# A change to a kernel

A Trainium2 kernel in raw Bass. Each change is traced through the code before it is run; then its result is given, and at the end why.

## The inputs

From the reference program:

~~~python
kernel_name = 'mk_adaln_d2_jaxref_r8_0af8b9'
~~~

The reference program's inputs, by name, type and shape:

~~~text
L0_attn_x: float32 [4, 1024, 128]
L0_attn_qkv_w: float32 [128, 384]
L0_attn_qkv_b: float32 [384]
L0_attn_out_w: float32 [128, 128]
L0_attn_out_b: float32 [128]
L0_attn_proj: float32 [16, 8, 64]
L0_ffn_Wr: float32 [128, 64]
L0_ffn_br: float32 [64]
L0_ffn_Wup: float32 [64, 128, 32]
L0_ffn_bup: float32 [64, 32]
L0_ffn_Wgate: float32 [64, 128, 32]
L0_ffn_bgate: float32 [64, 32]
L0_ffn_Wdown: float32 [64, 32, 128]
L0_ffn_bdown: float32 [64, 128]
L0_c: float32 [4, 128]
L0_wmod: float32 [128, 768]
L1_attn_W_qkv: float32 [384, 128]
L1_attn_W_out: float32 [128, 128]
L1_attn_b_out: float32 [128]
L1_ffn_w_gate: float32 [352, 128]
L1_ffn_w_up: float32 [352, 128]
L1_ffn_w_down: float32 [128, 352]
L1_c: float32 [4, 128]
L1_wmod: float32 [128, 768]
~~~

## The kernel

This version passes the check below. Parts that the changes do not touch are left out, as marked.

~~~python
from contextlib import ExitStack
import concourse.bass as bass
from concourse import mybir
F32 = mybir.dt.float32
# ... lines 5 to 10 stand in the diff
ds = bass.ds
P = 128
NB = 4
L = 1024
T = NB * L
ST = 512
NC = L // P
WS = 64.0
NH, HD, MF = 16, 8, 64
E, HH = 64, 32
GS, NG = 64, T // 64
BUDGET = NG * 16
EBLK = E * HH // P
FS = 32768.0
LN_EPS = 1e-5
FIRST = 1
I_FF = 352
NBLK = [128, 128, 96]
QW = 6 * P + I_FF
class Chain:
    def __init__(self, eng, sem, turn=None, per=0, first=0):
        self.eng, self.sem, self.turn, self.per, self.n, self.first = eng, sem, turn, per, 0, first
    def __call__(self, ins):
        self.n += 1
        ins.then_inc(self.sem, 1)
        base = 0 if self.turn is None else self.turn * self.per
        self.eng.wait_ge(self.sem, base + self.first + self.n)
# ... lines 38 to 47 left out
def fp4_scales(nc, step, src, n, w):
    sc, rc = w["sc"][:, 0:n // 16], w["rc"][:, 0:n // 16]
    mx = w.get("mx", sc)
    step(nc.vector.tensor_reduce(mx, blocks(src), AX.X, ALU.max, apply_absolute_value=True))
    step(nc.vector.scalar_tensor_tensor(sc, mx, 1.0 / 6.0, w["tiny"][:, 0:n // 16], ALU.mult, ALU.max))
    return nc.vector.reciprocal(rc, sc)
def fp4_divide(nc, src, n, w):
    return nc.vector.scalar_tensor_tensor(blocks(w["xn"][:, 0:n]), blocks(src), 1.0 - 2.0 ** -24,
                                          by_block(w["rc"][:, 0:n // 16]), ALU.mult, ALU.mult)
def fp4_normalise(nc, step, src, n, w):
    step(fp4_scales(nc, step, src, n, w))
    return fp4_divide(nc, src, n, w)
NORMALISE_STEPS = 3
def fp4_grid(nc, step, n, w):
# ... lines 62 to 64 left out
    return nc.vector.tensor_tensor(xn, xn, m, ALU.add)
GRID_STEPS = 2
def fp4_scale(nc, step, dst, n, w):
    xn = w["xn"][:, 0:n]
    step(nc.vector.tensor_tensor(xn, xn, w["m"][:, 0:n], ALU.subtract))
    return nc.vector.tensor_tensor(blocks(dst), blocks(xn), by_block(w["sc"][:, 0:n // 16]), ALU.mult)
SCALE_STEPS = 1
def fp4_quant(nc, step, src, dst, n, w):
    step(fp4_normalise(nc, step, src, n, w))
    step(fp4_grid(nc, step, n, w))
    return fp4_scale(nc, step, dst, n, w)
def program(nc, x, qkv_w, qkv_b, out_w, out_b, proj, Wr, br, Wup, bup, Wgate, bgate, Wdown, bdown,
# ... lines 77 to 81 left out
    with ctx:
        def sb(name, shape, dt=F32):
            return ctx.enter_context(nc.sbuf_tensor(name, shape, dt))
        def scoped(stage, kept=()):
            taken = []
            def stand(dma=(), ahead=()):
                engines = (nc.sync, nc.scalar, nc.vector, nc.gpsimd)
                for i, h in enumerate(taken + list(ahead)):
                    engines[i % len(engines)].sem_inc(h, 16 if h in dma else FIRST)
                nc.all_engine_barrier()
            def clear():
                nums = sorted(h.num for h in taken + list(kept))
                runs = [n for n in nums if n - 1 not in nums]
                for first in runs:
                    last = next(n for n in nums if n >= first and n + 1 not in nums)
                    nc.gpsimd.sem_clear(range(first, last + 1))
                nc.all_engine_barrier()
            def sem(name):
                taken.append(stage.enter_context(nc.semaphore(name)))
# ... lines 101 to 103 left out
        banks = ctx.enter_context(nc.psum_tensor("bank", [P, 8, ST], F32))
# ... lines 105 to 126 left out
        RS = sb("RS", [P, T // 2])
        keys = sb("keys", [P, T // 2])
# ... lines 129 to 142 left out
        s_ahead = {n: ctx.enter_context(nc.semaphore("ahead_" + n)) for n in ("wzero", "preset", "wq", "ew", "wg")}
        n_ahead = dict.fromkeys(("wq", "ew", "wg"), 16)
        v1 = ahead.enter_context(nc.sbuf_tensor("v1", [P, 2, 2, 4, NH, 32], F32))
        wq_n, wu_f, wg_f = RS[:, 0:QW], keys[:], F2f[:]
        with ExitStack() as tmp:
            sem, stand = scoped(tmp)
            def tb(name, shape, dt=F32):
                return tmp.enter_context(nc.sbuf_tensor("prep_" + name, shape, dt))
            NU = T // ST
# ... lines 152 to 154 left out
            xin = tb("xin", [P, NU, 4, P])
            sq = [tb(f"sq{i}", [P, ST]) for i in range(2)]
            rs, hf = ([tb(f"{n}{i}", [P, ST]) for i in range(4)] for n in ("rs", "hf"))
            xn = [tb(f"xn{i}", [P, ST]) for i in range(NU)]
# ... lines 159 to 162 left out
            s_x = [sem(f"prep_x{i}") for i in range(NU)]
# ... lines 164 to 171 left out
            with nc.allow_non_contiguous_dma("small transposed weights"), nc.Block() as block:
                @block.sync
                def _(sp):
                    def load(which, dst, src):
                        sp.dma_start(dst, src).then_inc(s_[which], 16)
# ... lines 177 to 191 left out
                    def load_ahead(which, dst, src):
                        sp.dma_start(dst, src).then_inc(s_ahead[which], 16)
                        n_ahead[which] += 16
                    sp.wait_ge(s_x[NU - 1], 32)
                    sp.wait_ge(s_ahead["wzero"], FIRST + 1)
                    for i, w in enumerate((w_gate, w_up)):
                        for k, n in enumerate(NBLK):
# ... lines 199 to 207 left out
                def _(pool):
                    step = Chain(pool, s_["const"], first=FIRST)
                    step(nc.gpsimd.memset(ident[:], 1.0))
                    step(nc.gpsimd.affine_select(out=ident[:], in_=ident[:], compare_op=ALU.is_equal, fill=0.0,
                                                 base=0, pattern=[[-1, P]], channel_multiplier=1))
# ... lines 213 to 218 left out
                    for half in range(2):
                        tri = causal[P // 2 * half:P // 2 * half + P // 2, :]
                        step(nc.gpsimd.affine_select(out=tri, in_=tri, compare_op=ALU.is_ge, fill=0.0, base=0,
                                                     pattern=[[1, P // 2]], channel_multiplier=-1))
                    step(nc.gpsimd.memset(identb[:], 1.0))
                    step(nc.gpsimd.affine_select(out=identb[:], in_=identb[:], compare_op=ALU.is_equal, fill=0.0,
                                                 base=0, pattern=[[-1, P]], channel_multiplier=1))
                    step(nc.gpsimd.memset(above[:], 0.0))
                    for half in range(2):
                        tri = above[P // 2 * half:P // 2 * half + P // 2, :]
                        step(nc.gpsimd.affine_select(out=tri, in_=tri, compare_op=ALU.is_ge, fill=-3e38, base=0,
# ... lines 230 to 233 left out
                    for part in range(2):
                        v = spread[E * part:E * part + E, :, :].rearrange("p k (a c) -> p k a c", c=HH)
                        step(nc.gpsimd.affine_select(out=v, in_=v, compare_op=ALU.is_equal, fill=0.0, base=0,
# ... lines 237 to 245 left out
                def _(act):
# ... lines 247 to 264 left out
                    for i in range(NU):
                        act.dma_start(xin[:, i], x_t[4 * i:4 * i + 4].rearrange("s p d -> p s d")).then_inc(s_x[i], 16)
                    for u in range(NU):
# ... lines 268 to 275 left out
                    inverse_root(NU - 1)
                    for u in range(NU - 4, NU):
                        h_high(u)
                @block.tensor
                def _(pe):
# ... lines 281 to 297 left out
                    for u in range(NU):
# ... lines 299 to 311 left out
                    centre(NU - 1)
                    variance(NU - 2)
                    variance(NU - 1)
                @block.vector
                def _(dve):
# ... lines 317 to 323 left out
                    def h_full(u):
# ... lines 325 to 327 left out
                        nc.vector.tensor_scalar(hf[u % 4][:], xn[u][:], mod[:, 0, 1, b:b + 1], mod[:, 0, 0, b:b + 1],
                                                ALU.mult, ALU.add).then_inc(s_["h"], 1)
                    def h_low(u):
                        upto(dve, "hi", u + 1)
                        upto(dve, "h", u + 1)
                        nc.vector.tensor_tensor(Hlo[:, cols(u)], hf[u % 4][:], Hhi[:, cols(u)],
                                                ALU.subtract).then_inc(s_["lo"], 1)
                    columns(0)
                    upto(dve, "const", N_FIRST)
                    nc.vector.tensor_tensor(centre_w[:], ident[:], mean_w[:], ALU.subtract).then_inc(s_["cw"], 1)
                    for u in range(1, NU):
                        columns(u)
                        if u == 6:
                            upto(dve, "mod", 1)
                            step(nc.vector.tensor_copy(mod[:].rearrange("p l j b -> p (l j b)"), psMod[:, 0:12 * NB]))
                            step(nc.vector.tensor_scalar(mod[:, :, 1, :], mod[:, :, 1, :], 1.0, None, ALU.add))
                        if u > 2:
                            normalise(u - 3)
                        if u == 4:
                            upto(dve, "ce", 1)
                            nc.vector.tensor_scalar(ce[:], ce[:], 1.0, None, ALU.add).then_inc(s_["w"], 1)
# ... lines 349 to 354 left out
                    step(nc.vector.scalar_tensor_tensor(Wqkv[1][:], w0[:], WS, Wqkv[0][:], ALU.mult, ALU.subtract))
                    for u in range(3):
                        h_full(u)
                        h_low(u)
                        normalise(u + 5)
                    for u in range(3, NU):
                        h_full(u)
                        if u > 3:
                            h_low(u - 1)
                    h_low(NU - 1)
        SORTED_RUN = L // 2
        SORT_LOCAL = []
        size = 2
        while size <= SORTED_RUN:
            m = size // 2
            SORT_LOCAL.append((size, m > 1))
            while m > 1:
                SORT_LOCAL.append((m, False))
                m //= 2
            size *= 2
        MERGE = [(2 * SORTED_RUN >> i, i == 0) for i in range((2 * SORTED_RUN).bit_length() - 1)]
        def compare_exchange(dst, src, size, flip):
            a = src.rearrange("p (n k) -> p n k", k=size)
            o = dst.rearrange("p (n k) -> p n k", k=size)
            m = size // 2
            first, second = a[:, :, 0:m], a[:, :, m:size]
            if flip:
                second = second[:, :, ::-1]
# ... lines 383 to 399 stand in the diff
                    return tmp.enter_context(nc.sbuf_tensor(f"{tag}_{name}", shape, F32))
                self.sq, self.xn, self.rs = (tb(n, [P, ST]) for n in ("sq", "xn", "rs"))
                self.hf = self.sq
                self.pr = tb("pr", [P, 4, E])
                self.mx, self.sm, self.rc = (tb(n, [P, 4]) for n in ("mx", "sm", "rc"))
                self.s = {n: sem(f"{tag}_{n}") for n in (
                    "cen", "sq", "xc", "var", "ln", "rs", "xn", "h", "hi", "lo", "r", "lg", "ex", "pr", "t", "td",
                    "dve")}
            def done(self, u, name):
                return self.s[name], FIRST + u + 1
            def logits_taken(self, u):
                return self.s["dve"], FIRST + 4 * u + 1
            def centre(self, pe, ps, s, u):
                nc.tensor.matmul(ps, centre_w[:], XT[:, s * ST:(s + 1) * ST], start=True,
# ... lines 414 to 466 left out
            def modulate(self, eng, s, u, ops=nc.vector):
                b = s // 2
                eng.wait_ge(*self.done(u, "xn"))
                ops.tensor_scalar(self.hf[:], self.xn[:], mod[:, 0, 4, b:b + 1], mod[:, 0, 3, b:b + 1],
                                  ALU.mult, ALU.add).then_inc(self.s["h"], 1)
            def h_low(self, eng, s, u, ops=nc.vector):
                own = slice(s * ST, (s + 1) * ST)
                eng.wait_ge(*self.done(u, "hi"))
                eng.wait_ge(*self.done(u, "h"))
                ops.tensor_tensor(Hlo[:, own], self.hf[:], Hhi[:, own], ALU.subtract).then_inc(self.s["lo"], 1)
            def less_maximum(self, dve, ps, u):
# ... lines 478 to 482 left out
                step(nc.vector.scalar_tensor_tensor(
                    lg[:], ps[:, 0:4 * E].rearrange("p (c e) -> p c e", e=E), 1.0 / WS,
                    brb[:].unsqueeze(1).to_broadcast([P, 4, E]), ALU.mult, ALU.add))
                step(nc.vector.tensor_reduce(self.mx[:], lg[:], AX.X, ALU.max))
                nc.vector.tensor_tensor(lg[:], lg[:], self.mx[:].unsqueeze(2).to_broadcast([P, 4, E]),
                                        ALU.subtract).then_inc(self.s["lg"], 1)
            def divide_by_sum(self, dve, u):
# ... lines 490 to 492 left out
                step(nc.vector.tensor_reduce(self.sm[:], ex[:], AX.X, ALU.add))
# ... lines 494 to 496 left out
            def take_scores(self, dve, ps, s, u):
                dve.wait_ge(*self.done(u, "t"))
                nc.vector.tensor_copy(RS[:, s * 256:(s + 1) * 256], ps[:, 0:256]).then_inc(self.s["td"], 1)
        def causal_attention():
            NCH, NU, HT = T // P, T // ST, P // 2
            with ExitStack() as tmp:
                sem, stand = scoped(tmp, kept=s_ahead.values())
                def tb(name, shape):
                    return tmp.enter_context(nc.sbuf_tensor("att_" + name, shape, F32))
                q, k = ([tb(f"{n}{i}", [P, ST]) for i in range(2)] for n in "qk")
                qk = [tb(f"qk{i}", [P, 4, 4, P]) for i in range(2)]
                kt = [tb(f"kt{i}", [P, NH * MF]) for i in range(2)]
                am = tb("am", [P, 2, NH // 2, HT])
                Ss = [[tb(f"Ss{j}{i}", [P, 256]) for i in range(2)] for j in range(2)]
                ob = tb("ob", [P, 256])
                den, rd = tb("den", [P, NH]), tb("rd", [P, NH])
                ck = tb("ck", [P, P])
                cT, yt = tb("cT", [P, ST]), tb("yt", [P, ST])
                sorting = tb("sorting", [P, 4 * SORTED_RUN])
                pads = [sorting[:, i * SORTED_RUN:(i + 1) * SORTED_RUN] for i in range(2)]
                mg = sorting[:, 2 * SORTED_RUN:]
                v1f = v1[:].rearrange("p s j c h e -> p s j c (h e)")
                psF, psX, psO, psM = bank[0:4], bank[4:6], bank[6], bank[7]
                added = [psM[:, 256:ST], psO[:, 256:ST]]
                wr_f, bd_f, w1_f, wo1_f = tb("wr_f", [P, E]), tb("bd_f", [P, P]), tb("w1_f", [P, 3, P]), tb("wo1_f", [P, P])
                wq_q = RS[:, 3 * 256:3 * 256 + QW]
# ... lines 523 to 529 stand in the diff
                n_load = dict.fromkeys(s_load, 16)
                rt = Router("att_rt", tmp, sem)
                feats_out = lambda t: (s_["fe"], FIRST + 4 * t)
                keys_out = lambda t: (s_["kte"], FIRST + 2 * t)
                chunks_out = lambda t: (s_["O"], FIRST + t)
                states = lambda t: FIRST + t - t // NC
                SORTS = {}
                for a, counts in enumerate(([6, 6, 6, 6, 6, 5, 5, 5], [8, 8, 8, 7, 7, 7], [7, 6, 6])):
                    first = 0
                    for i, n in enumerate(counts):
                        SORTS[13 + 8 * a + i] = (a, first, n)
# ... lines 541 to 546 stand in the diff
                    def _(sp):
                        def load(which, dst, src):
                            sp.dma_start(dst, src).then_inc(s_load[which], 16)
                            n_load[which] += 16
                        load("w1", w1_f[:], W_qkv1.rearrange("(a p) d -> p a d", p=P))
                        load("w1", wo1_f[:], W_out1[:, :])
                        load("wr", wr_f[:], Wr[:, :])
                        load("wr", brb[:], br[:].partition_broadcast(P))
                        for part in range(2):
                            load("wr", bd_f[E * part:E * part + E, :], bdown[:, :])
                        for n in s_load:
                            sp.wait_ge(s_load[n], n_load[n])
                    @block.gpsimd
                    def _(pool):
                        step = Chain(pool, s_["pw"], first=FIRST)
                        pool.wait_ge(s_load["wr"], n_load["wr"])
                        pool.wait_ge(s_ahead["ew"], n_ahead["ew"])
                        for (hi, lo), src in ((Wrs, wr_f[:]), (bd, bd_f[:]), (Wu, wu_f)):
                            step(nc.gpsimd.tensor_scalar(src, src, WS, None, ALU.mult))
                            step(nc.gpsimd.tensor_copy(hi[:], src))
                            step(nc.gpsimd.tensor_tensor(lo[:], src, hi[:], ALU.subtract))
                        step(nc.gpsimd.tensor_scalar(bg[:], bg[:], WS, None, ALU.mult))
                        def residual(s):
# ... lines 570 to 579 stand in the diff
                            for i in range(4):
                                tk = slice(s * ST + i * P, s * ST + i * P + P)
                                m = split_mm(nc, ps[:, i * P:(i + 1) * P], Hhi[:, tk], Hlo[:, tk],
                                             Wqkv[0][:, 2 * P:3 * P], Wqkv[1][:, 2 * P:3 * P])
                            m.then_inc(s_["v"], 1)
                        def project(s, i, ps):
                            cols = slice(s * ST, (s + 1) * ST)
                            split_mm(nc, ps, Wqkv[0][:, i * P:(i + 1) * P], Wqkv[1][:, i * P:(i + 1) * P],
                                     Hhi[:, cols], Hlo[:, cols]).then_inc(s_["qk"], 1)
                        def tokens(t):
                            return slice(t % 4 * P, t % 4 * P + P)
                        def features(t):
                            s = t // 4
                            pe.wait_ge(s_["qke"], FIRST + 2 * s + 2)
# ... lines 594 to 612 left out
                        def v_of(t, j, h):
                            at = 32 * h - 16 * (h % 2)
                            return v1f[:, t // 4 % 2, j, t % 4, at:at + 32]
# ... lines 616 to 619 left out
                        def scores(t):
                            pe.wait_ge(s_["fe"], FIRST + 4 * t + 4)
                            pe.wait_ge(s_["me"], FIRST + t)
                            for p in range(NH // 2):
                                for j in range(2):
                                    own = slice(HT * j, HT * j + HT)
                                    for half in range(2):
                                        rows = slice(64 * half, 64 * half + 64)
                                        m = nc.tensor.matmul(psX[half][own, p * HT:(p + 1) * HT],
                                                             qk[t % 2][rows, p // 2, 2 + p % 2, own],
                                                             qk[t % 2][rows, p // 2, p % 2, own], start=half == 0, stop=True,
# ... lines 631 to 633 left out
                        def state(t):
                            pe.wait_ge(s_["vd"], FIRST + 2 * (t // 4) + 2)
# ... lines 636 to 648 left out
                        def from_state(t):
# ... lines 650 to 652 left out
                            for g in range(2):
                                for j in range(first, 2):
                                    for r in range(4):
                                        p = 4 * g + r
                                        nc.tensor.matmul(psO[32 * r:32 * r + 32, g * P + j * HT:g * P + j * HT + HT],
                                                         Ss[j][t % 2][:, p * 32:(p + 1) * 32],
                                                         qk[t % 2][:, p // 2, p % 2, j * HT:j * HT + HT],
# ... lines 660 to 679 left out
                        def back(t):
                            pe.wait_ge(s_["o2"], FIRST + t + 1)
                            nc.tensor.transpose(psM[:, 0:P], ck[:], ident[:]).then_inc(s_["C"], 1)
                        def out_proj(s):
                            pe.wait_ge(s_["cd"], FIRST + 4 * s + 4)
                            nc.tensor.matmul(psX[0], Wo0[:], cT[:], start=True, stop=True).then_inc(s_["Y"], 1)
                        def weights(t):
# ... lines 687 to 692 left out
                            if t in (8, 12):
                                i = (8, 12).index(t)
                                pe.wait_ge(s_["wq"], FIRST + 1)
                                for k, n in enumerate(NBLK):
# ... lines 697 to 700 left out
                            if t == 16:
                                for k, n in enumerate(NBLK):
# ... lines 703 to 705 left out
                        def even_bank_taken(t):
                            s, ph = t // 4, t % 4
                            if ph == 0 and s > 1:
                                pe.wait_ge(*rt.done(s - 2, "td"))
                            if ph == 1 and s > 0:
                                pe.wait_ge(s_["yd"], FIRST + s)
                            if ph == 2 and s > 0:
                                pe.wait_ge(*rt.done(s - 1, "ln"))
                            if ph == 3 and s > 0:
                                pe.wait_ge(*rt.logits_taken(s - 1))
                        def odd_bank_taken(t):
                            s, ph = t // 4, t % 4
# ... lines 718 to 720 left out
                            if ph == 1 and s + 1 < NU:
                                pe.wait_ge(s_["qke"], FIRST + 2 * s + 3)
                            if ph == 2 and s + 1 < NU:
                                pe.wait_ge(s_["qke"], FIRST + 2 * s + 4)
                            if ph == 3 and s + 1 < NU:
                                pe.wait_ge(s_["vd"], FIRST + 2 * s + 4)
                        def chunk(t):
                            s, ph = t // 4, t % 4
# ... lines 729 to 732 left out
                            if t > 1:
                                pe.wait_ge(s_["cd"], FIRST + t - 1)
                            state(t)
                            if t + 1 < NCH:
# ... lines 737 to 740 left out
                            if ph in (1, 2) and s > 0:
                                pe.wait_ge(s_["me"], FIRST + t + 1)
                            pe.wait_ge(s_["mo"], FIRST + t + 1)
                            if ph == 0:
                                weights(t)
                            if ph == 1 and s > 0:
                                out_proj(s - 1)
                            if ph == 2 and s > 0:
                                pe.wait_ge(s_["xu"], FIRST + s)
                                rt.centre(pe, psX[0], s - 1, s - 1)
                            if ph in (1, 2) and s + 1 < NU:
                                project(s + 1, ph - 1, psX[1])
                            if ph == 3 and s + 1 < NU:
# ... lines 754 to 758 left out
                            if ph == 0 and s > 1:
                                pe.wait_ge(s_["me"], FIRST + t + 1)
                                rt.scores_back(pe, psX[0], s - 2)
                            if ph == 2 and s > 0:
                                pe.wait_ge(*rt.done(s - 1, "xc"))
                                rt.variance(pe, psX[0], s - 1)
                            if ph == 3 and s > 0:
# ... lines 766 to 768 left out
                            if t + 1 < NCH:
# ... lines 770 to 778 left out
                        for t in range(NCH):
                            chunk(t)
                        pe.wait_ge(s_["Od"], FIRST + NCH)
                        pe.wait_ge(s_["cd"], FIRST + NCH - 1)
                        by_token(NCH - 1)
                        pe.wait_ge(*rt.logits_taken(NU - 2))
                        rt.scores_back(pe, psX[1], NU - 2)
                        back(NCH - 1)
                        out_proj(NU - 1)
                    @block.scalar
                    def _(act):
                        def projected(s, i, ps):
                            if s > 1:
                                act.wait_ge(s_["kt"], FIRST + 2 * (4 * s - 4))
                            act.wait_ge(s_["qk"], FIRST + 2 * s + i + 1)
                            nc.scalar.activation((q, k)[i][s % 2][:], ps, ACT.Identity, bias=bqk[:, i:i + 1],
                                                 scale=1.0 / WS).then_inc(s_["qke"], 1)
                        def features(t, r):
# ... lines 797 to 799 left out
                            nc.scalar.activation(qk[t % 2][:, r, :, :].rearrange("p a l -> p (a l)"), psF[r],
# ... lines 801 to 819 left out
                        def finished(t):
                            act.wait_ge(s_["Y"], FIRST + t // 4)
                            act.wait_ge(s_["C"], FIRST + t + 1)
                            nc.scalar.copy(cT[:, t % 4 * P:(t % 4 + 1) * P], psM[:, 0:P]).then_inc(s_["cd"], 1)
                        def gated(s):
                            act.wait_ge(s_["gates"], FIRST + 1)
                            act.wait_ge(s_["Y"], FIRST + s + 1)
                            act.wait_ge(s_["xu"], FIRST + s)
                            nc.scalar.activation(yt[:], psX[0], ACT.Identity, bias=ga_bo[:, 0, s // 2:s // 2 + 1],
                                                 scale=mod[:, 0, 2, s // 2:s // 2 + 1]).then_inc(s_["yd"], 1)
                        def chunk(t):
                            s, ph = t // 4, t % 4
                            masked(t)
                            for r in range(4):
                                if r == 2 and ph == 3 and s > 0:
                                    rt.h_high(act, s - 1, s - 1)
                                if t + 1 < NCH:
                                    features(t + 1, r)
                            if ph == 1 and s > 0:
                                gated(s - 1)
                            if ph == 2 and s > 0:
                                rt.square(act, psX[0], s - 1)
                                rt.centred(act, psX[0], s - 1)
                            if ph in (1, 2) and s + 1 < NU:
                                projected(s + 1, ph - 1, psX[1])
# ... lines 845 to 847 left out
                            if ph == 2 and s > 0:
                                rt.log_variance(act, psX[0], s - 1)
                            if t + 1 < NCH:
                                keys_by_token(t + 1)
                            if ph == 2 and s > 0:
                                rt.inverse_root(act, s - 1)
                            if ph == 3 and s > 0:
# ... lines 855 to 861 left out
                        for t in range(NCH):
                            chunk(t)
                        finished(NCH - 1)
                        gated(NU - 1)
                    @block.vector
                    def _(dve):
                        def values(s, ps):
# ... lines 869 to 873 left out
                            for j in range(2):
                                rows = slice(HT * j, HT * j + HT)
                                nc.vector.scalar_tensor_tensor(
# ... lines 877 to 879 left out
                                    ALU.add).then_inc(s_["vd"], 1)
# ... lines 881 to 887 left out
                        def state(t, j):
                            before = Ss[j][t % 2]
# ... lines 890 to 899 left out
                            else:
                                ins = nc.vector.tensor_tensor(behind[:], before[:], added[j], ALU.add)
                            ins.then_inc(s_[f"Sv{j}"], 1)
                        def divide(t):
                            res = psM[:, 0:256].rearrange("p (a c) -> p a c", c=16)
                            dve.wait_ge(s_["To"], FIRST + t + 1)
                            dve.wait_ge(s_["C"], FIRST + t)
                            nc.vector.tensor_scalar(den[:], res[:, :, HD], 1e-6, None, ALU.add).then_inc(s_["den"], 1)
                            dve.wait_ge(s_["den"], FIRST + t + 1)
                            nc.vector.reciprocal(rd[:], den[:]).then_inc(s_["rd"], 1)
                            dve.wait_ge(s_["rd"], FIRST + t + 1)
                            nc.vector.tensor_tensor(ck[:].rearrange("p (a c) -> p a c", c=HD), res[:, :, 0:HD],
                                                    rd[:].unsqueeze(2).to_broadcast([P, NH, HD]),
                                                    ALU.mult).then_inc(s_["o2"], 1)
                        def sort(t, part):
                            if t in SORTS:
# ... lines 916 to 922 stand in the diff
                                cut = [0, n // 4, n * 5 // 8, n]
                                for i in range(first + cut[part], first + cut[part + 1]):
                                    if i == 0:
                                        for a in range(2):
                                            dve.wait_ge(s_[f"sort{a}"], FIRST + len(SORT_LOCAL))
                                    dve.wait_ge(s_["mg"], FIRST + i)
                                    compare_exchange(pair[(i + 1) % 2], pair[i % 2], *MERGE[i]).then_inc(s_["mg"], 1)
                        prepare = Chain(dve, s_["w1"], first=FIRST)
                        def weights(t):
                            n = QW
                            if t == 4:
                                dve.wait_ge(s_["w1T"], FIRST + 1)
                                w1 = psX[1][:, 0:3 * P]
                                prepare(nc.vector.tensor_scalar(W1[0][:], w1, WS, None, ALU.mult))
                                nc.vector.scalar_tensor_tensor(W1[1][:], w1, WS, W1[0][:], ALU.mult, ALU.subtract)
                                nc.vector.tensor_copy(Wo1[:], psX[1][:, 3 * P:4 * P]).then_inc(s_["wqd"], 1)
                            if t == 1:
                                prepare(nc.vector.tensor_scalar(mod[:, :, 4, :], mod[:, :, 4, :], 1.0, None, ALU.add))
                                for j in (2, 5):
# ... lines 942 to 945 left out
                                    prepare(nc.vector.scalar_tensor_tensor(gate, sgn[:], 1.0, mag[:], ALU.subtract,
# ... lines 947 to 968 left out
                            if t in (10, 11):
                                half = slice((t - 10) * E * HH // 2, (t - 9) * E * HH // 2)
                                nc.vector.scalar_tensor_tensor(Wg[1][:, half], wg_f[:, half], WS, Wg[0][:, half],
                                                               ALU.mult, ALU.subtract)
                            if t == 16:
                                dve.wait_ge(s_["dn"], FIRST + 1)
                                for k, n in enumerate(NBLK):
# ... lines 976 to 978 left out
                        def chunk(t):
                            c, s, ph = t % NC, t // 4, t % 4
                            masked(t)
                            if ph == 3 and s > 0:
# ... lines 983 to 986 left out
                            sort(t, 0)
                            if t > 0:
                                divide(t - 1)
                            if ph == 0 and s > 1:
                                rt.divide_by_sum(dve, s - 2)
                            if ph == 3 and s + 1 < NU:
                                values(s + 1, psX[1])
                            sort(t, 1)
                            if ph == 3 and s > 0:
# ... lines 996 to 999 left out
                            if ph == 0 and s > 1:
                                rt.take_scores(dve, psX[0], s - 2, s - 2)
                            sort(t, 2)
                        values(0, psM)
                        for t in range(NCH):
                            chunk(t)
                        rt.divide_by_sum(dve, NU - 2)
                        divide(NCH - 1)
                        rt.take_scores(dve, psX[1], NU - 2, NU - 2)
                        own = slice((NU - 1) * ST, NU * ST)
                        dve.wait_ge(s_["yd"], FIRST + NU)
                        nc.vector.tensor_tensor(XT[:, own], XT[:, own], yt[:], ALU.add).then_inc(s_["xu"], 1)
        def experts(sem, ug, at, spare, route_done, beside):
            NT, AHEAD, NJ = T // ST, 2, EBLK // 4
            parts = ((slice(0, 3), slice(3, 6)), (slice(0, 2), slice(2, 5)))
            pg = [ug[:, at[i]:at[i] + parts[i][1].stop, :] for i in range(2)]
            rec, y = [ug[:, at[2], :], ug[:, at[3], :]], ug[:, at[4], :]
            hh = [RS[:, i * ST:(i + 1) * ST] for i in range(4)]
# ... lines 1018 to 1021 left out
            s_pg = [[sem(f"ex_pg{i}{part}") for part in "ab"] for i in range(2)]
# ... lines 1023 to 1036 left out
            def load(sp, t, j, part):
                own, base = parts[j % 2][part], 11 * (j // 2) + 6 * (j % 2)
                sp.dma_start(pg[j % 2][:, own, :], hidden[:, ds(t, 1), base + own.start:base + own.stop, :].rearrange(
                    "p t k c -> p (t k) c")).then_inc(s_pg[j % 2][part], 16)
            def on_sp(sp):
                def buffer_used(t, j, part):
                    for i in (2 * part, 2 * part + 1):
                        sp.wait_ge(s_hh[i], FIRST + t * 4 + j + 1)
                route_done(sp, 0)
                with sp.Fori(0, NT - 1) as t:
                    for j in range(NJ):
                        for part in range(2):
                            buffer_used(t, j, part)
                            load(sp, t + (j + 2) // NJ, (j + 2) % NJ, part)
                for j in range(NJ - 2):
                    for part in range(2):
                        buffer_used(NT - 1, j, part)
                        load(sp, NT - 1, j + 2, part)
            def on_pool(pool):
                for t in range(NT):
                    for j in range(NJ):
                        for part in range(2):
                            pool.wait_ge(s_pg[j % 2][part], 16 + 16 * (t * 2 + j // 2 + 1))
                            own = parts[j % 2][part]
                            if own.stop - own.start < 3:
                                continue
                            u, g = (pg[j % 2][:, own.stop - i, :] for i in (2, 1))
                            nc.gpsimd.tensor_tensor(u, u, g, ALU.mult).then_inc(s_pp, 1)
            def on_pe(pe):
# ... lines 1066 to 1073 left out
                def tile(t, j, b, before):
                    cols = ds(t * ST, ST)
                    if before is None:
                        route_done(pe, 0)
                    for k in range(EBLK + AHEAD):
# ... lines 1079 to 1096 left out
                        if before is not None and k == 5:
                            centre(t - 1)
                        if before is not None and k == 8:
                            upto(pe, s_dd, t + 1)
                            variance(t - 1)
                        if before is None:
# ... lines 1103 to 1106 left out
            def on_act(act):
# ... lines 1108 to 1119 left out
                def tile(t, j, b, before):
                    if before is not None:
                        normal(t - 1, before)
# ... lines 1123 to 1125 left out
            def on_dve(dve):
                def normalise(t, b):
# ... lines 1128 to 1132 left out
                    nc.vector.tensor_scalar(hf[:], xn[:], mod[:, 1, 1, ds(b, 1)], mod[:, 1, 0, ds(b, 1)],
                                            ALU.mult, ALU.add).then_inc(s_h, 1)
                def h_low(t):
                    own = ds(t * ST, ST)
                    upto(dve, s_hi, t + 1)
                    upto(dve, s_h, t + 1)
                    nc.vector.tensor_tensor(Hlo[:, own], hf[:], Hhi[:, own], ALU.subtract).then_inc(s_lo, 1)
                def tile(t, j, b, before):
                    cols = ds(t * ST, ST)
                    for k in range(EBLK):
# ... lines 1143 to 1151 left out
                        if k == 1:
                            upto(dve, s_D, t + 1)
                            nc.vector.tensor_scalar(rec[0][:], psD[:, :], FS * 1e-6, WS, ALU.add,
                                                    ALU.mult).then_inc(s_dd, 1)
                        if k in (2, 4, 6, 8):
                            part = slice((k // 2 - 1) * P, k // 2 * P)
                            upto(dve, s_dd, t + 1)
                            nc.vector.reciprocal(rec[1][:, part], rec[0][:, part]).then_inc(s_rec, 1)
                        if before is not None and k == 13:
                            normalise(t - 1, before)
                        if before is not None and k == EBLK - 1:
                            h_low(t - 1)
                        if before is None:
# ... lines 1165 to 1169 left out
                    nc.vector.scalar_tensor_tensor(XT[:, cols], y[:], mod[:, 0, 5, ds(b, 1)],
                                                   XT[:, cols], ALU.mult, ALU.add).then_inc(s_x, 1)
                tiles(dve, tile)
                normalise(NT - 1, NB - 1)
                h_low(NT - 1)
            return on_sp, on_pe, on_act, on_dve, on_pool, load, s_pg[0] + s_pg[1]
        def route():
# ... lines 1177 to 1180 left out
            BY_DVE = AT_SWAP + 10
            IN_ROUNDS, AHEAD = 14, 14
# ... lines 1183 to 1190 left out
            with ExitStack() as tmp:
                sem, stand = scoped(tmp)
                def tb(name, shape, dt=F32):
                    return tmp.enter_context(nc.sbuf_tensor("so_" + name, shape, dt))
# ... lines 1195 to 1200 left out
                key = [keys, tb("key1", [P, W])]
# ... lines 1202 to 1208 left out
                G, lo, pre, gm, chosen = (scr[:, 32 * i:32 * i + n] for i, n in enumerate((32, 1, 32, 32, 32)))
# ... lines 1210 to 1216 left out
                pads = [tb(f"pad{i}", [P, SORTED_RUN]) for i in range(2)]
                ug = tb("ug", [P, NU_ + NG_UG, ST])
                u = [ug[:, i, :] for i in range(NU_)]
                g = [ug[:, NU_ + i, :] for i in range(NG_UG)] + [t[:] for t in pads]
# ... lines 1221 to 1230 left out
                s_fl, s_fd, s_vh, s_vo, s_cg, s_cgt, s_ends, s_ofs, s_f, s_le, s_sorted, s_vr = (
                    sem("so_" + n) for n in ("fl", "fd", "vh", "vo", "cg", "cgt", "ends", "ofs", "f", "le", "sorted", "vr"))
                N_MASKS = 22
                last, LAST = NB - 1, T // ST - 1
                rt = Router("so_rt", tmp, sem)
# ... lines 1236 to 1254 left out
                def low_parts(dve, i):
                    cols = slice(*PIECES[i])
                    dve.wait_ge(s_f, FIRST + i + 1)
                    nc.vector.scalar_tensor_tensor(flo[:, cols], other[:, cols], FS, fhi[:, cols], ALU.mult,
                                                   ALU.subtract).then_inc(s_fl, 1)
# ... lines 1260 to 1263 left out
                def to_experts(pe, n):
# ... lines 1265 to 1269 left out
                    for part, src in enumerate((fhi, flo)):
                        out = slice(E * part, E * part + E)
# ... lines 1272 to 1315 left out
                ex_sp, ex_pe, ex_act, ex_dve, ex_pool, ex_load, s_pg = experts(
                    sem, ug, AT, [t[:] for t in (rt.sq, rt.rs, rt.xn, pads[0])],
                    route_done, beside)
                stand(dma=s_store + s_off + s_pg)
                with nc.allow_low_precision("counts up to 2048, exact in float16"), nc.Block() as block:
# ... lines 1321 to 1414 left out
                    def _(pe):
# ... lines 1416 to 1431 left out
                        at = BY_DVE + AHEAD
# ... lines 1433 to 1464 left out
                    def _(dve):
# ... lines 1466 to 1479 left out
                        def products(n):
                            nonlocal made_n
                            for m in range(made_n, made_n + n):
# ... lines 1483 to 1488 left out
                                nc.vector.scalar_tensor_tensor(made[i % NM][:], psG[m % 3][:, :], bg[:, k:k + 1],
                                                               u[i % NU_][:], ALU.add, ALU.mult).then_inc(s_made, 1)
# ... lines 1491 to 1495 left out
                        held = len(SORT_LOCAL) - n
# ... lines 1497 to 1504 left out
                        dve.wait_ge(s_sort, FIRST + len(SORT_LOCAL))
                        dve.wait_ge(s_held, FIRST + len(SORT_LOCAL) - HELD)
                        cur, at = key[0], 0
                        def exchange(size, flip, cols=slice(0, W)):
                            nonlocal cur, at
                            at = 1 - at
# ... lines 1511 to 1527 left out
                        cur, at = key[0], 0
# ... lines 1529 to 1538 left out
                        for r in range(ROUNDS):
# ... lines 1540 to 1543 left out
                            nc.vector.tensor_reduce(cnt[:], cmp_[:], AX.X, ALU.add).then_inc(s_cnt, 1)
# ... lines 1545 to 1557 left out
                        nc.vector.tensor_tensor(sel[:], pre, gt[:], ALU.add).then_inc(s_sel, 1)
# ... lines 1559 to 1593 left out
        def last_layer(H32):
            EPS = 1e-6
            NT, CH = T // ST, ST // P
            with ExitStack() as tmp:
                sem, stand = scoped(tmp)
                def tb(name, shape):
                    return tmp.enter_context(nc.sbuf_tensor("la_" + name, shape, F32))
# ... lines 1601 to 1604 left out
                dn, rd = tb("dn", [P, CH]), tb("rd", [P, CH])
                at, ot = ([tb(f"{n}{j}", [P, ST]) for j in range(2)] for n in ("at", "ot"))
# ... lines 1607 to 1626 left out
                def ff(name, shape, dt=F32):
                    return tmp.enter_context(nc.sbuf_tensor("ff_" + name, shape, dt))
# ... lines 1629 to 1645 left out
                s_hs, s_T1, s_xq, s_T2, s_e2, s_GU, s_sg, s_m, s_T3, s_e3, s_hq, s_Y, s_xo, s_T4, s_e4, s_out, s_dve = (
                    sem("ff_" + n) for n in ("hs", "T1", "xq", "T2", "e2", "GU", "sg", "m", "T3", "e3", "hq", "Y", "xo",
# ... lines 1648 to 1656 left out
                with nc.Block() as block:
                    @block.gpsimd
                    def _(pool):
                        for i in range(4):
                            nc.gpsimd.memset(vt[i][:, :, P:P + 1], 1.0).then_inc(s_["one"], 1)
                        for t in range(NT - 1):
                            w, n = work_h[t % 2], CH * I_FF
                            pool.wait_ge(s_round, FIRST + t + 1)
                            nc.gpsimd.tensor_tensor(w["xn"][:], w["xn"][:], w["m"][:], ALU.subtract).then_inc(s_grid, 1)
# ... lines 1666 to 1670 left out
                    def _(pe):
# ... lines 1672 to 1778 left out
                        def hidden_back(t, k, ps):
# ... lines 1780 to 1784 left out
                            for c in range(CH):
                                at = c * I_FF + k * P
# ... lines 1787 to 1981 left out
                    def _(dve):
                        def keys(g):
                            upto(dve, "v", g + 1)
                            upto(dve, "acc", g - 3)
                            nc.vector.tensor_scalar(kt[g % 4][:], psKV[g % 2].rearrange(
                                "p (i a e) -> p i a e", i=2, a=2)[:, :, 0, :], 0.0, WS * EPS, ALU.max,
                                ALU.add).then_inc(s_["k"], 1)
                        def queries(t):
                            upto(dve, "q", t + 1)
                            nc.vector.tensor_scalar(qT[:, t * ST:(t + 1) * ST], psQ, 0.0, WS * EPS, ALU.max,
                                                    ALU.add).then_inc(s_["qd"], 1)
# ... lines 1993 to 2001 left out
                        def divide(t):
# ... lines 2003 to 2008 left out
                            nc.vector.reciprocal(rd[:], dn[:]).then_inc(s_["rd"], 1)
# ... lines 2010 to 2014 left out
                            nc.vector.tensor_scalar(at[t % 2][:, (CH - 1) * P:ST], num[CH - 1][:, 0:P],
                                                    rd[:, CH - 1:CH], None, ALU.mult).then_inc(s_["at"], 1)
                        def add_x(t):
                            own = slice(t * ST, (t + 1) * ST)
                            upto(dve, "ot", t + 1)
                            nc.vector.tensor_tensor(XT[:, own], XT[:, own], ot[t % 2][:], ALU.add).then_inc(s_["x"], 1)
# ... lines 2021 to 2079 left out
                        def add_out(t):
# ... lines 2081 to 2083 left out
                            nc.vector.scalar_tensor_tensor(xo[:], psY[:, :], gate[:, t:t + 1], XT[:, t * ST:(t + 1) * ST],
                                                           ALU.mult, ALU.add).then_inc(s_xo, 1)
# ... lines 2086 to 2142 left out
def kernel(**inputs):
# ... lines 2144 to 2149 left out
    for name in _INS:
        a = _np.ascontiguousarray(inputs[name])
        arrays[f"in_{name}_dram"] = a
        args.append(nc.dram_tensor(f"in_{name}_dram", a.shape, _mybir.dt.from_np(a.dtype), kind="ExternalInput").ap())
    for i, (shape, dtype) in enumerate(_OUTS):
        dt = _mybir.dt.from_np(_np.dtype(dtype))
        args.append(nc.dram_tensor(f"out_{i}_dram", shape, dt, kind="ExternalOutput").ap())
# ... lines 2157 to 2159 left out
~~~

## The check

Each version is built for the chip and then run in the instruction-level simulator with its race detector on. The run must end, and the outputs must be finite and agree with the reference within bounds. A version can fail by a data race, a semaphore race, a deadlock, NaN or inf, wrong values, a read of memory that it has not written, or a refusal by the build. The simulator fills memory that was never written with NaN and refuses most reads of bytes that still belong to an earlier tile.

## Change 1, to the kernel above

~~~diff
--- before.py
+++ after.py
@@ -5,6 +5,7 @@
 F16 = mybir.dt.float16
 BF16 = mybir.dt.bfloat16
 U32 = mybir.dt.uint32
+I32 = mybir.dt.int32
 ALU = mybir.AluOpType
 ACT = mybir.ActivationFunctionType
 AX = mybir.AxisListType
@@ -383,17 +384,29 @@
             nc.vector.tensor_tensor(o[:, :, 0:m], first, second, ALU.max)
             return nc.vector.tensor_tensor(o[:, :, m:size], first, second, ALU.min)
         HELD = 19
-        def sort_local(dve, a, stepped, base, pads, scores_in, first, last):
+        def sort_tiles(a, i, pads):
             held = HELD if a == 2 else None
             own = slice(a * SORTED_RUN, (a + 1) * SORTED_RUN)
+            src = RS[:, own] if i == 0 else keys[:, own] if i == held else pads[(i + 1) % 2][:]
+            dst = keys[:, own] if i + 1 in (len(SORT_LOCAL), held) else pads[i % 2][:]
+            return dst, src
+        def halves(tile, size):
+            h = tile.rearrange("p (n k) -> p n k", k=size)
+            return h[:, :, 0:size // 2], h[:, :, size // 2:size]
+        def sort_local(dve, a, stepped, base, pads, scores_in, first, last, greater=None, before=None):
             for i in range(first, last):
                 if i == 0:
                     for ready in scores_in:
                         dve.wait_ge(*ready)
                 dve.wait_ge(stepped, base + i)
-                src = RS[:, own] if i == 0 else keys[:, own] if i == held else pads[(i + 1) % 2][:]
-                dst = keys[:, own] if i + 1 in (len(SORT_LOCAL), held) else pads[i % 2][:]
-                compare_exchange(dst, src, *SORT_LOCAL[i]).then_inc(stepped, 1)
+                if i == 0 and before is not None:
+                    dve.wait_ge(before, FIRST + len(SORT_LOCAL))
+                dst, src = sort_tiles(a, i, pads)
+                if greater is not None and i == last - 1:
+                    size = SORT_LOCAL[i][0]
+                    nc.vector.tensor_tensor(halves(dst, size)[0], *halves(src, size), ALU.max).then_inc(greater, 1)
+                else:
+                    compare_exchange(dst, src, *SORT_LOCAL[i]).then_inc(stepped, 1)
         class Router:
             def __init__(self, tag, tmp, sem):
                 def tb(name, shape):
@@ -523,7 +536,7 @@
                 work = {"xn": tb("wq_xn", [P, QW]), "m": sorting, "tiny": tiny}
                 work |= {k: tb("wq_" + k, [P, QW // 16]) for k in ("sc", "rc")}
                 names = ("f", "fe", "kt", "kte", "S0", "S1", "Sv0", "Sv1", "Ae", "Ao", "me", "mo", "O", "Od", "To", "den",
-                         "rd", "o2", "C", "cd", "Y", "yd", "xu", "qk", "qke", "v", "vd", "sort0", "sort1", "sort2",
+                         "rd", "o2", "C", "cd", "Y", "yd", "xu", "qk", "qke", "v", "vd", "sort0", "sort1", "sort2", "greater", "both",
                          "mg", "gates", "w1T", "w1", "wq", "wqd", "gu", "dn", "pw")
                 s_ = {n: sem("att_" + n) for n in names}
                 s_load = {n: sem("att_load_" + n) for n in ("w1", "wr")}
@@ -541,6 +554,14 @@
                         first += n
                     assert first == (len(SORT_LOCAL) if a < 2 else HELD)
                 MERGES = {27: (0, 5), 28: (5, 5)}
+                SHARED = []
+                for t, (a, first, n) in sorted(SORTS.items()):
+                    cut = [0, n // 4, n * 5 // 8, n]
+                    for part in range(3):
+                        i = first + cut[part + 1] - 1
+                        if cut[part + 1] > cut[part] and i > 0 and not SORT_LOCAL[i][1]:
+                            SHARED.append((t, part, a, i))
+                both = tmp.enter_context(nc.sbuf_tensor("att_both", [P, SORTED_RUN // 2], I32))
                 stand(dma=list(s_load.values()))
                 with nc.allow_non_contiguous_dma("small transposed weights"), nc.Block() as block:
                     @block.sync
@@ -570,10 +591,32 @@
                             cols = slice(s * ST, (s + 1) * ST)
                             pool.wait_ge(s_["yd"], FIRST + s + 1)
                             nc.gpsimd.tensor_tensor(XT[:, cols], XT[:, cols], yt[:], ALU.add).then_inc(s_["xu"], 1)
-                        for s in range(NU - 1):
-                            residual(s)
-                            rt.modulate(pool, s, s, ops=nc.gpsimd)
-                            rt.h_low(pool, s, s, ops=nc.gpsimd)
+                        def lesser(t, part):
+                            for k, (at, p, a, i) in enumerate(SHARED):
+                                if (at, p) == (t, part):
+                                    dst, src = sort_tiles(a, i, pads)
+                                    size = SORT_LOCAL[i][0]
+                                    first, second = halves(src, size)
+                                    upper, lower = halves(dst, size)
+                                    total = both[:].rearrange("p (n k) -> p n k", k=size // 2)
+                                    pool.wait_ge(s_[f"sort{a}"], FIRST + i)
+                                    nc.gpsimd.tensor_tensor(total, first.bitcast(I32), second.bitcast(I32),
+                                                            ALU.add).then_inc(s_["both"], 1)
+                                    pool.wait_ge(s_["both"], FIRST + k + 1)
+                                    pool.wait_ge(s_["greater"], FIRST + k + 1)
+                                    nc.gpsimd.tensor_tensor(lower.bitcast(I32), total, upper.bitcast(I32),
+                                                            ALU.subtract).then_inc(s_[f"sort{a}"], 1)
+                        for t in range(4, NCH):
+                            s, ph = t // 4 - 1, t % 4
+                            if ph == 3:
+                                rt.modulate(pool, s, s, ops=nc.gpsimd)
+                            lesser(t, 0)
+                            if ph == 3:
+                                rt.h_low(pool, s, s, ops=nc.gpsimd)
+                            lesser(t, 1)
+                            if ph == 1:
+                                residual(s)
+                            lesser(t, 2)
                     @block.tensor
                     def _(pe):
                         def project_values(s, ps):
@@ -916,7 +959,9 @@
                                 a, first, n = SORTS[t]
                                 cut = [0, n // 4, n * 5 // 8, n]
                                 sort_local(dve, a, s_[f"sort{a}"], FIRST, pads, (rt.done(2 * a + 1, "td"),),
-                                           first + cut[part], first + cut[part + 1])
+                                           first + cut[part], first + cut[part + 1],
+                                           s_["greater"] if any(x[:2] == (t, part) for x in SHARED) else None,
+                                           s_[f"sort{a - 1}"] if a > 0 else None)
                             if t in MERGES:
                                 first, n = MERGES[t]
                                 pair = (keys[:, 0:2 * SORTED_RUN], mg)
~~~

### Trace

**1. The diff, hunk by hunk.**
- `I32` is added.
- `sort_local` is split into `sort_tiles` and `halves`. It gains `greater` and `before`: on the last step of a part, DVE may write only the max half and increment `greater`.
- The semaphores `att_greater` and `att_both` are added.
- The list `SHARED` and the tensor `att_both` [P, 256] int32 (1 KiB per partition) are added.
- The Pool loop over `s` becomes a loop over `t` in 4..31, with `lesser` placed between `modulate`, `h_low` and `residual`.
- The DVE call passes `greater` for shared parts, and `sort{a-1}` as `before`.

**2. Which steps are shared.** `SORTED_RUN` is 512, so `SORT_LOCAL` has 1+2+...+9 = 45 entries. The stepped ones are i = 1, 3, 6, 10, 15, 21, 28 and 36. Index 0 is (2, False), since m > 1 fails there. The counts sum to 45, 45 and 19.
- t=13, n=6, cut [0,1,3,6]. Part 0 ends at i=0 and is excluded by `i > 0`. Part 1 ends at i=2, unstepped, and is shared as k=0. Part 2 ends at i=5 and is shared as k=1.
- t=20, first=40, n=5, cut [0,1,3,5]. The last indices are 40, 42 and 44, all shared. Step 44 writes `keys`.
- t=31, first=13, n=6. The last indices are 13, 15 and 18. Step 15 is stepped and excluded. Step 18 writes `keys` through `held`.

No part is empty, so `i == last - 1` on DVE meets exactly the entry Pool finds. Flipped steps never enter `halves`.

**3. Does the handshake order one shared step?** At t=13, k=0, i=2, DVE waits sort0 >= FIRST+2, writes the upper half of `pads[0]` from `pads[1]`, and increments `greater` to FIRST+1. Pool waits sort0 >= FIRST+2, adds the two source halves into `both`, and increments `both`. It then waits both >= FIRST+1 and `greater` >= FIRST+1, subtracts into the lower half, and raises sort0 to FIRST+3. DVE step 3 waits sort0 >= FIRST+3 before it overwrites `pads[1]`. By then Pool's add has completed through `both`, and DVE's own read has completed through `greater`. The Trainium skill warns that consecutive Pool instructions are no barrier between its cores; `pool.wait_ge(s_["both"], FIRST + k + 1)` covers that.

**4. Can the next add overwrite `both` too early?** The next shared i' is at least i+1 and waits sort >= FIRST+i', which includes the increment of the previous subtract. Across runs, k moves from a=0 to a=1. DVE's i=0 of a=1 waits sort0 >= FIRST+45 through `before`, and Pool's first wait on sort1 comes after that increment. The old read of `both` is therefore finished.

**5. Reuse of the pads between runs.** Step 44 of run 0 reads `pads[1]`, and step 43 left data there. Run 1 at t=21 writes `pads[0]` first. Without `before`, DVE could outrun Pool's last operation; the new wait on FIRST + 45 stops it. Run 2 does the same with sort1. The merges at 27 and 28 wait for both sorts at 45 and use `mg`, columns 1024 on, which are disjoint from the pads.

**6. Two engines increment sort{a}: can a wait be met by the wrong one?** Each increment follows a wait for the previous value, so only one can be pending. `greater` is incremented only by DVE. DVE cannot reach its next shared step before Pool ends the current one. No ambiguous value is reachable.

**7. Does the interleaved Pool order form a cycle?** Take t=17 (ph 1, s=3 in Pool). Pool runs `lesser(17,0)`, `lesser(17,1)`, `residual(3)`, `lesser(17,2)`. DVE's part 1 sits behind `divide(16)`, which needs `To` from PE chunk 17. PE's wait on `xu` for that residual comes in chunk 18, and ACT's `gated(3)` waits only for xu >= FIRST+3, given by `residual(2)` at t=13. No edge returns.

At t=19 (ph 3), Pool runs `modulate(3)`, `lesser(19,0)`, `h_low(3)`, `lesser(19,1)`. ACT's `h_high(3)` at r == 2 needs `xn`. `h_low` needs DVE's part 0, but DVE's part 0 needs neither `lo` nor logits in the printed lines. `values(4)` and part 1 come after it. `modulate` needs `xn`. If DVE wrote `xn` only after part 1, a cycle would close, but those DVE lines are left out. A DVE block under the same guard stands before `sort(t, 0)`, and ACT uses the result early in the chunk, so nothing printed shows the bad order.

**8. Is any residual or h_low lost?** t = 4..31 gives s = 0..6. Each s meets ph 1 once and ph 3 once, equal to `range(NU - 1)`. The order residual, modulate, h_low is kept. DVE still adds the last residual after yd reaches FIRST+8, and `gated(7)` needs xu = FIRST+7, given at t=29. Run 2's last lesser at t=31 falls inside the block.

**9. Shapes and names.** For size 2, `total` is [P,256,1] and each half is [P,256,1]. For size 256 they are [P,2,128]. The bitcast keeps the width at 4 bytes. The tensor and the semaphore both named att_both resemble `den` and `rd`, already used for both kinds. The second caller of `sort_local`, if unchanged, gets None defaults and the old path. `pads` are SBUF, so Pool reads no PSUM. The space total cannot be formed from the printed lines; growth is 1 KiB.

**10. Is the arithmetic exact?** The lesser is first + second − max on bit patterns. The max is one of the two patterns, so integer arithmetic yields the other. The scores are softmax quotients in [0, 1], so the sum stays at or under 0x7F000000. The Trainium skill states that a GpSimd add with all operands of one 32-bit integer dtype is exact. Here `first.bitcast(I32)`, `second.bitcast(I32)` and `both` in I32 satisfy that. For the subtract the skill says nothing explicit; its reason, that the cores add integers natively, suggests the same path, with all three operands I32 again. Were the subtract done in fp32, rounding near 2^31 would move keys by dozens of ulps and could change the selection. This stays the main open point.

**11. First reads.** `both` is written by the add before the subtract reads it. `upper` is written before `greater` rises. The lower half is written before sort{a} releases DVE.

**12. Weighing.** No race, ambiguous wait or printed cycle was found. The riskiest new access is Pool's read of `src` and write of `lower` beside DVE. It is closed by `dve.wait_ge(stepped, base + i)` and Pool's own wait on `sort{a}`, together with the waits on `greater` and `both`, and between runs by `before`. What remains is exactness of the integer subtract (wrong values), then SBUF space, then the unseen place of `xn`. The forecast is a pass.

Verdict before the run: it passes the check (chance of passing: 72 in 100).

### Result

The version passed the check. It also gave the right result on a Trainium2 chip.

## Why change 1 passed

A near version failed with a data race:

~~~text
RaceCondition: Single-core race (core 0)
WRITE(att_sorting) without proper synchronization with prior op READ(att_sorting) which is Pool instruction #93, but this WRITE is only synchronized with Pool instructions through #92.
Prior Instruction I-770 :  PL TensorTensor wait:S[att_sort0]>=45 out=[dt.int32@att_both_set:[[256, 128], [1, 256]]] in=[dt.int32@att_sorting_set+512:[[2048, 128], [2, 256]], dt.int32@att_sorting_set+513:[[2048, 128], [2, 256]]] op=AluOpType.add  update:S[att_both]++1
[cut]
~~~

From that version to this one:

~~~diff
--- before.py
+++ after.py
@@ -394,5 +394,5 @@
             h = tile.rearrange("p (n k) -> p n k", k=size)
             return h[:, :, 0:size // 2], h[:, :, size // 2:size]
-        def sort_local(dve, a, stepped, base, pads, scores_in, first, last, greater=None):
+        def sort_local(dve, a, stepped, base, pads, scores_in, first, last, greater=None, before=None):
             for i in range(first, last):
                 if i == 0:
@@ -400,4 +400,6 @@
                         dve.wait_ge(*ready)
                 dve.wait_ge(stepped, base + i)
+                if i == 0 and before is not None:
+                    dve.wait_ge(before, FIRST + len(SORT_LOCAL))
                 dst, src = sort_tiles(a, i, pads)
                 if greater is not None and i == last - 1:
@@ -959,5 +961,6 @@
                                 sort_local(dve, a, s_[f"sort{a}"], FIRST, pads, (rt.done(2 * a + 1, "td"),),
                                            first + cut[part], first + cut[part + 1],
-                                           s_["greater"] if any(x[:2] == (t, part) for x in SHARED) else None)
+                                           s_["greater"] if any(x[:2] == (t, part) for x in SHARED) else None,
+                                           s_[f"sort{a - 1}"] if a > 0 else None)
                             if t in MERGES:
                                 first, n = MERGES[t]
~~~

The riskiest place is the handover from one sort run to the next, where both runs share `pads`. Inside a run, `dve.wait_ge(stepped, base + i)` orders DVE behind Pool, because Pool's subtract raises `sort{a}`. Run 1 steps on `sort1`, so that line says nothing about Pool's last work under `sort0`.

The near version lacked `before`. Its message names Pool's add I-770, which waits `att_sort0>=45` (FIRST+44, step 44) and reads `att_sorting` from +512, that is `pads[1]`. The write is not named. It is likely run 1's step 1 at t=21, which writes `pads[1]`; step 0 writes `pads[0]`. The message shows that write ordered only through Pool #92, one short of the add.

`dve.wait_ge(before, FIRST + len(SORT_LOCAL))` demands `sort0` at 46, which only the subtract of step 44 gives. That subtract waits for `both`, so the add has completed. Run 2 waits on `sort1` likewise.

The rule comes from the code and the message: a buffer shared by runs with separate semaphores needs a wait that covers the earlier run's last reader when that reader is on another engine. Within Pool, `pool.wait_ge(s_["both"], FIRST + k + 1)` meets the Trainium skill's GPSIMD warning that consecutive Pool instructions are no barrier.

The trace in hindsight. The forecast was right. Step 5 decided it, naming the DVE overrun that `before` stops.

Two details are false. Step 5, "wait for both sorts at 45": the merge waits `FIRST + len(SORT_LOCAL)`, which is 46, since the message's 45 is FIRST+44. Step 7, "`values(4)`": at t=19 `s` is 4 and the call is `values(s + 1, psX[1])`, so `values(5)`. Neither changes the ordering.

Step 7 rested on left-out DVE lines for `xn`, and step 9 on an unformed space total; the pass settles both. Step 10's doubt over the Pool integer subtract is settled for these inputs by the right result on the chip.

To carry over. When part of each step moves to another engine and successive runs reuse scratch under separate semaphores, check that the new run's first writes wait for the other engine's last read in the old run.
